# A change to a kernel

A Trainium2 kernel in Tile for eight cores. Each change is traced through the code before it is run; then its result is given, and at the end why.

## The inputs

From the reference program:

~~~python
kernel_name = 'mk_adj_resnorm_d4_adj_r2_0f46ea'
~~~

The reference program's inputs, by name, type and shape, before any split over the cores:

~~~text
x: bfloat16 [32, 256, 128]
adj: bfloat16 [256, 256]
L0_gnn_bias_in: bfloat16 [256, 128]
L0_gnn_bias_out: bfloat16 [256, 128]
L0_gnn_gate_w_in: bfloat16 [128, 1]
L0_gnn_gate_b_in: bfloat16 [256, 1]
L0_gnn_gate_w_out: bfloat16 [128, 1]
L0_gnn_gate_b_out: bfloat16 [256, 1]
L0_gnn_loop_gate: bfloat16 [128, 1]
L1_gnn_W1: bfloat16 [256, 128]
L1_gnn_b1: bfloat16 [256]
L1_gnn_g1: bfloat16 [256]
L1_gnn_be1: bfloat16 [256]
L1_gnn_W2: bfloat16 [128, 256]
L1_gnn_b2: bfloat16 [128]
L1_gnn_g2: bfloat16 [128]
L1_gnn_be2: bfloat16 [128]
L2_gnn_W: bfloat16 [128, 128]
L2_gnn_a: bfloat16 [256, 1]
L3_gnn_Wg0: bfloat16 [128, 128]
L3_gnn_bg0: bfloat16 [128]
L3_gnn_Wg1: bfloat16 [128, 128]
L3_gnn_bg1: bfloat16 [128]
L3_gnn_Wih: bfloat16 [4, 512, 128]
L3_gnn_Whh: bfloat16 [4, 512, 128]
L3_gnn_bih: bfloat16 [4, 512]
L3_gnn_bhh: bfloat16 [4, 512]
~~~

## The kernel

This version passes the check below.

~~~python
import numpy as np
import ml_dtypes
import concourse.bass as bass
import concourse.tile as tile
from concourse import mybir
from concourse.libnrt import ArmIdentity
from concourse.replica_groups import get_dma_mask_from_physical
F32 = mybir.dt.float32
BF = mybir.dt.bfloat16
ACTF = mybir.ActivationFunctionType
ALU = mybir.AluOpType
AX = mybir.AxisListType
P = 128
B, N, D = 4, 256, 128
EPS = 1e-5
NEG = -1.0e30
GROUPS = [list(range(8))]
def input_shard_spec():
    return {"x": (("core_a", "core_b", "hbm"), None, None)}
def _sel_consts():
    out = np.zeros((40, 6), np.float32)
    for r in range(8):
        for k, col in enumerate((0, 2, 1, 3, 3)):
            out[r * 5 + k, col] = 1.0 / 8
        for k, w in enumerate((0.5, 0.5, 0.5 / 512, 0.5)):
            out[r * 4 + k, 4 + k % 2] = w / 8
    return out
def kernel(tc, ins, outs):
    nc = tc.nc
    out = outs[0][:, :, :]
    ins = {k: v[tuple(slice(None) for _ in v.shape)] for k, v in ins.items()}
    V, S, T, G = nc.vector, nc.scalar, nc.tensor, nc.gpsimd
    mm = T.matmul
    id_dram = nc.inline_tensor(np.eye(P, dtype=np.float32).astype(ml_dtypes.bfloat16), name="eye")
    sel_dram = nc.inline_tensor(_sel_consts(), name="sel")
    with tc.sbuf_pool(name="const", bufs=1) as cp, tc.sbuf_pool(name="work", bufs=2) as wp:
        def ct(shape, dt, name):
            return cp.tile(shape, dt, name=name)
        x_sb = ct([P, B, 2, D], BF, "x_sb")
        ident_t = ct([P, P], BF, "ident")
        ident = ident_t[:]
        adj_sb = ct([P, 2, N], BF, "adj_sb")
        gw = ct([P, 3], BF, "gw")
        gb = ct([P, 3, 2], BF, "gb")
        bio = ct([P, 2, 2, D], BF, "bio")
        ones = ct([P, 512], BF, "ones")
        for h, q in enumerate((nc.sync, nc.scalar)):
            q.dma_start(out=x_sb[:, 2 * h : 2 * h + 2].rearrange("p b c d -> p b (c d)"), in_=ins["x"][2 * h : 2 * h + 2].rearrange("b (p c) d -> p b (c d)", c=2))
        nc.gpsimd.dma_start(out=ident, in_=id_dram[:, :])
        nc.sync.dma_start(out=adj_sb[:].rearrange("p c m -> p (c m)"), in_=ins["adj"].rearrange("(p c) m -> p (c m)", c=2))
        S.preload_act_table_set("natural_log_exp_and_others")
        V.memset(gb[:], 0.0)
        V.memset(ones[:], 1.0)
        lb = ct([P, 16, D], BF, "lb")
        V.memset(lb[:], 0.0)
        mean_t = ct([P, P], BF, "meanm")
        meanm = mean_t[:]
        V.memset(meanm, 1.0 / P)
        epst = ct([P, 3], F32, "epst")
        V.memset(epst[:, 0:1], EPS)
        V.memset(epst[:, 1:2], 1.0)
        V.memset(epst[:, 2:3], (EPS / D) ** 0.5)
        eps_c, one_c = epst[:, 0:1], epst[:, 1:2]
        mhalf = ct([P, 8], F32, "mhalf")
        V.memset(mhalf[:], -0.5)
        for k, io in enumerate(("in", "out")):
            nc.gpsimd.dma_start(out=gb[:, k, :], in_=ins["L0_gnn_gate_b_" + io].rearrange("(p c) o -> p (c o)", c=2))
        for k, nm in enumerate(("L0_gnn_gate_w_in", "L0_gnn_gate_w_out", "L0_gnn_loop_gate")):
            (nc.sync if k == 1 else nc.scalar).dma_start(out=gw[:, k : k + 1], in_=ins[nm])
        for k, io in ((1, "out"), (0, "in")):
            nc.sync.dma_start(out=bio[:, k].rearrange("p c d -> p (c d)"), in_=ins["L0_gnn_bias_" + io].rearrange("(p c) d -> p (c d)", c=2))
        w1 = ct([P, 2, D], BF, "w1")
        nc.sync.dma_start(out=w1[:], in_=ins["L1_gnn_W1"].rearrange("(k h) d -> h k d", k=2))
        w2 = ct([P, 2, P], BF, "w2")
        nc.sync.dma_start(out=w2[:].rearrange("o k h -> o (k h)"), in_=ins["L1_gnn_W2"])
        sel = ct([40, 6], F32, "sel")
        nc.gpsimd.dma_start(out=sel[:], in_=sel_dram[:, :])
        prm = ct([8, P], BF, "prm")
        nc.gpsimd.dma_start(out=prm[0:2, :], in_=ins["L2_gnn_a"].rearrange("(k d) o -> k (d o)", k=2))
        nc.gpsimd.dma_start(out=prm[2:4, :], in_=ins["L1_gnn_g1"].rearrange("(k d) -> k d", k=2))
        nc.sync.dma_start(out=prm[4:6, :], in_=ins["L1_gnn_be1"].rearrange("(k d) -> k d", k=2))
        nc.sync.dma_start(out=prm[6:7, :], in_=ins["L1_gnn_g2"].rearrange("(k d) -> k d", k=1))
        nc.sync.dma_start(out=prm[7:8, :], in_=ins["L1_gnn_be2"].rearrange("(k d) -> k d", k=1))
        wl2 = ct([P, D], BF, "wl2")
        nc.sync.dma_start(out=wl2[:], in_=ins["L2_gnn_W"])
        wih = ct([P, 16, D], BF, "wih")
        whh = ct([P, 16, D], BF, "whh")
        for w, nm in ((wih, "L3_gnn_Wih"), (whh, "L3_gnn_Whh")):
            nc.sync.dma_start(out=w[:], in_=ins[nm].rearrange("l (g h) d -> h (l g) d", g=4))
        wg = ct([P, 2, D], BF, "wg")
        bg = ct([P, 2, D], BF, "bg")
        for k in range(2):
            nc.sync.dma_start(out=wg[:, k], in_=ins[f"L3_gnn_Wg{k}"])
            nc.sync.dma_start(out=bg[:, k], in_=ins[f"L3_gnn_bg{k}"].rearrange("(k d) -> k d", k=1).to_broadcast([P, D]))
        for k, nm in enumerate(("L3_gnn_bih", "L3_gnn_bhh")):
            nc.sync.dma_start(out=lb[k : k + 1].rearrange("k l d -> k (l d)"), in_=ins[nm].rearrange("(k l) d -> k (l d)", k=1))
        cenm_t = ct([P, P], BF, "cenm")
        cenm = cenm_t[:]
        V.tensor_scalar(cenm, ident, -1.0 / P, None, ALU.add)
        identf_t = ct([P, P], F32, "identf")
        identf = identf_t[:]
        V.tensor_copy(identf, ident)
        cenmf_t = ct([P, P], F32, "cenmf")
        cenmf = cenmf_t[:]
        V.tensor_scalar(cenmf, ident, -1.0 / P, None, ALU.add)
        sel4, sel2 = sel[0:40, 0:4], sel[0:32, 4:6]
        every1 = ct([40, P], F32, "every1")
        every2 = ct([32, P], F32, "every2")
        def rsqrt(dst, src, shift):
            S.activation(dst, src, ACTF.Ln, bias=shift)
            S.activation(dst, dst, ACTF.Exp, scale=-0.5)
        fl = lambda t: t.rearrange("d b c p -> d (b c p)")
        GR = range(2)
        ET = mybir.EngineType
        order = tc.manual_schedule(engines={ET.PE, ET.Activation, ET.DVE, ET.Pool})
        order.__enter__()
        BANK = 2048
        taken = []
        with tc.psum_pool(name="pp1", bufs=7) as pp:
            def pst(dt=F32, cols=512):
                taken.append(len(taken) % 7)
                return pp.tile([P, cols], dt, tag="ps", name="ps", bufs=7, offset=0)
            def warm(n, cols=512):
                pt = pp.tile([P, 512], F32, tag="warm", name="warm", bufs=1, offset=7 * BANK)
                for i in range(n):
                    mm(pt[:, 0:cols], lhsT=ones[:, 0:P], rhs=ones[:, 0:cols], start=True, stop=True)
            def allreduce(rows, k, every, sel, fill):
                ps = pst()
                for i, (stat, rhs) in enumerate(rows):
                    mm(ps[:k, 0:P], lhsT=stat, rhs=rhs, start=(i == 0), stop=(i == len(rows) - 1))
                row = wp.tile([k, P], F32, name=f"strow{k}")
                V.tensor_copy(row[:], ps[:k, 0:P])
                with tc.collective(replica_groups=GROUPS, shared_outs=[every[:]], sems=1) as cc:
                    (recv,) = cc.sems
                    inc = cc.remote_dma_broadcast_einops(every[:], row[:], remote_sem=recv, repeat="R k c -> S (R k) c")
                    fill()
                    cc.wait_inc(recv, inc, acquire=[every[:]])
                ps2 = pst()
                mm(ps2[:, 0 : sel.shape[1]], lhsT=every[:], rhs=sel, start=True, stop=True)
                return ps2
            warm(5)
            dneg = wp.tile([P, 2, P], BF, name="dneg")
            for c in range(2):
                V.scalar_tensor_tensor(dneg[:, c, :], adj_sb[:, c, c::2], -1.0, ident, ALU.mult, ALU.mult)
            xT = ct([P, B, 2, P], BF, "xT")
            for h in range(2):
                px = pst(BF, 512)
                px4 = px[:].rearrange("d (b c p) -> d b c p", b=2, c=2)
                for b in range(2):
                    for c in range(2):
                        T.transpose(px4[:, b, c, :], x_sb[:, 2 * h + b, c, :], ident)
                (V.tensor_copy if h else S.copy)(xT[:, 2 * h : 2 * h + 2].rearrange("d b c p -> d (b c p)"), px[:])
            pa = pst(BF, 512)
            pa4 = pa[:].rearrange("q (cm cn p) -> q cm cn p", cm=2, cn=2)
            for cm in range(2):
                for cn in range(2):
                    T.transpose(pa4[:, cm, cn, :], adj_sb[:, cn, cm::2], ident)
            pg = pst()
            pg4 = pg[:, 0:24].rearrange("p (k b c) -> p k b c", k=3, b=B)
            for b in range(B):
                mm(pg4[:, :, b, :], lhsT=ident, rhs=gb[:], start=(b == 0), stop=False)
            for b in range(B):
                for c in range(2):
                    mm(pg4[:, :, b, c], lhsT=xT[:, b, c, :], rhs=gw[:], start=False, stop=(b == B - 1 and c == 1))
            gt = wp.tile([P, 3, B, 2], F32, name="gt")
            gtf = gt[:].rearrange("p k b c -> p (k b c)")
            S.activation(gtf, pg[:, 0:24], ACTF.Exp, scale=-1.0)
            adjT = ct([P, 2, 2, P], BF, "adjT")
            V.tensor_copy(adjT[:].rearrange("q a b p -> q (a b p)"), pa[:])
            adj4 = adjT[:].rearrange("q a b p -> q (a b) p")
            adjf = [adjT[:, cm].rearrange("q c p -> q (c p)") for cm in range(2)]
            eye2 = ident.unsqueeze(1).to_broadcast([P, 2, P])
            pd = pst()
            for cm in range(2):
                mm(pd[:, 0:N].rearrange("q (c p) -> q p c", c=2), lhsT=ones[:, 0:P], rhs=adj_sb[:, cm, :].rearrange("q (p c) -> q p c", c=2), start=(cm == 0), stop=False)
            for cm in range(2):
                mm(pd[:, 0:N], lhsT=ones[:, 0:P], rhs=adjf[cm], start=False, stop=False)
            mm(pd[:, 0:N], lhsT=ones[:, 0:P], rhs=dneg[:].rearrange("q c p -> q (c p)"), start=False, stop=False)
            for c in range(2):
                for cm in range(2):
                    mm(pd[:, N + c : N + c + 1], lhsT=adj_sb[:, cm, c::2], rhs=ones[:, 0:1], start=False, stop=False)
                for cm in range(2):
                    mm(pd[:, N + c : N + c + 1], lhsT=adjT[:, cm, c, :], rhs=ones[:, 0:1], start=False, stop=False)
                mm(pd[:, N + c : N + c + 1], lhsT=dneg[:, c, :], rhs=ones[:, 0:1], start=False, stop=(c == 1))
            pys = []
            for c in range(2):
                py = pst()
                for cm in range(2):
                    mm(py[:].rearrange("p (b d) -> p b d", b=B), lhsT=adjT[:, cm, c, :], rhs=x_sb[:, :, cm, :], start=(cm == 0), stop=(cm == 1))
                pys.append(py)
            gs = wp.tile([P, 4, B, 2], F32, name="gs")
            V.tensor_scalar(gtf, gtf, 1.0, None, ALU.add)
            V.reciprocal(gs[:, 0:3].rearrange("p k b c -> p (k b c)"), gtf)
            V.tensor_tensor(out=gs[:, 3], in0=gs[:, 0], in1=gs[:, 1], op=ALU.add)
            an = wp.tile([P, 2, 2, P], BF, name="an")
            for cm in range(2):
                G.tensor_copy(an[:, cm, 1 - cm, :], adjT[:, cm, 1 - cm, :])
            dinv = ct([P, 2 * P + 2], F32, "dinv")
            dinv3 = dinv[:, 0:N].rearrange("q (c p) -> q c p", c=2)
            def gate(k, c):
                return gs[:, k, :, c : c + 1].to_broadcast([P, B, D])
            tt = [[wp.tile([P, B, D], BF, name=f"t{k}") for k in range(4)] for c in range(2)]
            pms = [pst() for c in range(2)]
            pw = pst(BF, 512)
            w12T = ct([P, 4, P], BF, "w12T")
            for c in range(2):
                t1, t2, t3, t4 = tt[c]
                G.tensor_tensor(out=t4[:], in0=bio[:, 1, c : c + 1, :].to_broadcast([P, B, D]), in1=gate(1, c), op=ALU.mult)
                for b in range(B):
                    S.activation(t2[:, b, :], x_sb[:, b, c, :], ACTF.Copy, scale=gs[:, 2, b, c : c + 1])
                if c == 1:
                    rsqrt(dinv[:], pd[:, 0 : N + 2], one_c)
                (G if c else V).tensor_tensor(out=t3[:], in0=bio[:, 0, c : c + 1, :].to_broadcast([P, B, D]), in1=gate(0, c), op=ALU.mult)
                V.tensor_tensor(out=t1[:], in0=pys[c][:].rearrange("p (b d) -> p b d", b=B), in1=gate(3, c), op=ALU.mult)
                for i, t in enumerate((t4, t1, t2, t3) if c else (t3, t4, t2, t1)):
                    mm(pms[c][:], lhsT=ident, rhs=t[:].rearrange("p b d -> p (b d)"), start=(i == 0), stop=(i == 3))
                if c == 0:
                    for k in range(2):
                        T.transpose(pw[:, k * P : (k + 1) * P], w1[:, k, :], ident)
                        T.transpose(pw[:, (2 + k) * P : (3 + k) * P], w2[:, k, :], ident)
            warm(4)
            pprm = pst(BF, 512)
            T.transpose(pprm[:, 0:8], prm[:], ident[0:8, 0:8])
            T.transpose(pprm[:, P : 2 * P], wl2[:], ident)
            prmF = ct([P, 8], F32, "prmF")
            wa = ct([P, 2], BF, "wa")
            prmT = wp.tile([P, 2], BF, name="prmT")
            wl2T = wp.tile([P, P], BF, name="wl2T")
            S.copy(w12T[:].rearrange("q k p -> q (k p)"), pw[:])
            G.tensor_tensor(out=an[:].rearrange("q a b p -> q (a b) p")[:, 0::3, :], in0=adj4[:, 0::3, :], in1=eye2, op=ALU.add)
            ahat = ct([P, 2, 2, P], BF, "ahat")
            anD = wp.tile([P, 2, 2, P], F32, name="anD")
            ars = ct([P, 2], F32, "ars")
            arsb = ct([P, 2], BF, "arsb")
            for cm in range(2):
                G.tensor_tensor(out=anD[:, cm], in0=an[:, cm], in1=dinv3, op=ALU.mult)
            def scale_rows(cm):
                S.activation(ahat[:, cm].rearrange("q c p -> q (c p)"), anD[:, cm].rearrange("q c p -> q (c p)"), ACTF.Copy, scale=dinv[:, N + cm : N + cm + 1], accum_out=ars[:, cm : cm + 1])
            asum = ct([P, 2, P], BF, "asum")
            maskr = ct([P, 2, 2, P], BF, "maskr")
            G.tensor_tensor(out=asum[:], in0=adjT[:, 0], in1=adjT[:, 1], op=ALU.add)
            x1 = ct([P, B, 2, D], BF, "x1")
            vs = [wp.tile([P, B, D], BF, name="v") for c in range(2)]
            mvs = [wp.tile([P, B, 2], F32, name="mv") for c in range(2)]
            rss = [wp.tile([P, B], F32, name="rs") for c in range(2)]
            nms = [wp.tile([P, B], F32, name="nm") for c in range(2)]
            def apply1(c, bs, eng):
                for b in bs:
                    if eng is S:
                        S.activation(x1[:, b, c, :], vs[c][:, b, :], ACTF.Identity, bias=nms[c][:, b : b + 1], scale=rss[c][:, b : b + 1])
                    else:
                        V.tensor_scalar(x1[:, b, c, :], vs[c][:, b, :], mvs[c][:, b, 0:1], rss[c][:, b : b + 1], ALU.subtract, ALU.mult)
            for c in range(2):
                v = vs[c]
                V.scalar_tensor_tensor(v[:], pms[c][:].rearrange("p (b d) -> p b d", b=B), 0.0, x_sb[:, :, c, :], ALU.max, ALU.add)
                if c == 1:
                    V.scalar_tensor_tensor(nms[0][:], mvs[0][:, :, 0], -1.0, rss[0][:], ALU.mult, ALU.mult)
                    scale_rows(0)
                    apply1(0, (0, 1), S)
                st = wp.tile([P, B, 6], F32, name="st")
                for b in range(B):
                    V.bn_stats(st[:, b, :], v[:, b, :])
                for b in range(B):
                    V.bn_aggr(mvs[c][:, b, :], st[:, b, :])
                rsqrt(rss[c][:], mvs[c][:, :, 1], eps_c)
            apply1(0, (2, 3), V)
            scale_rows(1)
            G.tensor_scalar(arsb[:], ars[:], 1.0 / (B * N), None, ALU.mult)
            V.tensor_copy(prmF[:], pprm[:, 0:8])
            V.tensor_copy(prmT[:], pprm[:, 0:2])
            V.tensor_copy(wl2T[:], pprm[:, P : 2 * P])
            apply1(1, (0,), V)
            V.scalar_tensor_tensor(nms[1][:], mvs[1][:, :, 0], -1.0, rss[1][:], ALU.mult, ALU.mult)
            apply1(1, (3,), S)
            apply1(1, (1, 2), V)
            aggT = ct([P, B, N], BF, "aggT")
            z = [[None, None], [None, None]]
            st1 = wp.tile([P, 2, 6], F32, name="st1")
            paggs = [pst() for b in range(B)]
            psm = pst()
            for cm in range(2):
                for b in range(B):
                    if cm == 0 and b == 3:
                        warm(2)
                    mm(paggs[b][:, 0:N], lhsT=x1[:, b, cm, :], rhs=ahat[:, cm].rearrange("q c p -> q (c p)"), start=(cm == 0), stop=(cm == 1))
            for b in range(B):
                (V.tensor_copy if b % 2 else S.copy)(aggT[:, b], paggs[b][:, 0:N])
            stat1 = wp.tile([P, 5], F32, name="stat1")
            magg = wp.tile([P, 5], BF, name="magg")
            G.memset(stat1[:], 0.0)
            G.memset(magg[:], 0.0)
            junk = wp.tile([P, 512], BF, name="junk")
            for h in range(2):
                for k in range(2):
                    z[k][h] = pst()
                for i in range(2):
                    for k in range(2):
                        mm(z[k][h][:, i * N : (i + 1) * N], lhsT=w12T[:, k, :], rhs=aggT[:, 2 * h + i], start=(i == 0), stop=(i == 1))
                V.bn_stats(st1[:, h, :], z[0][h][:])
                S.activation(junk[:], z[1][h][:], ACTF.Square, scale=(B * N) ** -0.5, accum_out=stat1[:, 3 + h : 4 + h])
                if h == 0:
                    for cm in range(2):
                        for b in range(B):
                            mm(psm[:, 0:1], lhsT=x1[:, b, cm, :], rhs=arsb[:, cm : cm + 1], start=(cm == 0 and b == 0), stop=(cm == 1 and b == B - 1))
                    V.tensor_copy(magg[:, 2:3], psm[:, 0:1])
            V.bn_aggr(stat1[:, 0:2], st1[:].rearrange("p h s -> p (h s)"))
            V.scalar_tensor_tensor(stat1[:, 1:2], stat1[:, 0:1], stat1[:, 0:1], stat1[:, 1:2], ALU.mult, ALU.add)
            wihT = ct([P, 16, P], BF, "wihT")
            whhT = ct([P, 16, P], BF, "whhT")
            def spare():
                return pp.tile([P, 512], BF, tag="warm", name="spare", bufs=1, offset=7 * BANK)
            def lstm_weights(src, dst, q, eng, tile=None):
                pt = tile or pst(BF, 512)
                for i in range(4):
                    T.transpose(pt[:, i * P : (i + 1) * P], src[:, 4 * q + i, :], ident)
                eng(dst[:, 4 * q : 4 * q + 4].rearrange("d g h -> d (g h)"), pt)
            x1T = ct([P, B, N], BF, "x1T")
            def x1_T(h, eng):
                px = pst(BF, 512)
                px4 = px[:].rearrange("d (b c p) -> d b c p", b=2, c=2)
                for b in range(2):
                    for c in range(2):
                        T.transpose(px4[:, b, c, :], x1[:, 2 * h + b, c, :], ident)
                eng(x1T[:, 2 * h : 2 * h + 2].rearrange("d b n -> d (b n)"), px[:])
            for h in range(2):
                x1_T(h, S.copy)
            lstm_weights(wih, wihT, 0, S.copy, spare())
            def fill1():
                pwa = pst()
                mm(pwa[:, 0:2], lhsT=wl2T[:], rhs=prmT[:], start=True, stop=True)
                V.tensor_copy(wa[:], pwa[:, 0:2])
                for c in range(2):
                    V.tensor_scalar(maskr[:, c].rearrange("p c q -> p q c"), adj_sb[:, c, :].rearrange("p (q c) -> p q c", c=2), 0.0, NEG, ALU.is_equal, ALU.mult)
                warm(2)
            psc = [[None, None] for g in GR]
            pcs = []
            def fill2():
                for g in GR:
                    pc = pst()
                    mm(pc[:].rearrange("d (b n) -> d b n", b=2), lhsT=cenm, rhs=x1T[:, g::2, :], start=True, stop=False)
                    pcs.append(pc)
                lstm_weights(wih, wihT, 3, S.copy, spare())
                lstm_weights(whh, whhT, 1, lambda d, s_: S.copy(d, s_[:]))
            def masks(g):
                for ci in range(2):
                    psc[g][ci] = pst()
                    mm(psc[g][ci][:].rearrange("p (b j) -> p b j", b=2), lhsT=ident, rhs=maskr[:, ci : ci + 1].rearrange("p a c q -> p a (c q)").to_broadcast([P, 2, N]), start=True, stop=False)
            def bn_rs(ps, k, gamma):
                m2 = wp.tile([P, k], F32, name=f"m2_{k}")
                for i in range(k):
                    V.tensor_scalar(m2[:, i : i + 1], ps[:, i : i + 1], ps[:, i : i + 1], ps[:, k + i : k + i + 1], ALU.mult, ALU.subtract)
                rs = wp.tile([P, k], F32, name=f"rs_{k}")
                S.activation(rs[:], m2[:], ACTF.Ln, bias=eps_c, scale=-1.0)
                S.activation(rs[:], rs[:], ACTF.Exp, scale=-0.5)
                mg = wp.tile([P, k], F32, name=f"mg_{k}")
                V.tensor_tensor(out=mg[:], in0=ps[:, 0:k], in1=gamma, op=ALU.mult)
                return rs, mg
            rs1, mg1 = bn_rs(allreduce([(magg[:], w12T[:, 1, :]), (stat1[:], identf)], 5, every1, sel4, fill1), 2, prmF[:, 2:4])
            nmg1 = wp.tile([P, 1], F32, name="nmg1")
            V.tensor_scalar(nmg1[:], mg1[:, 0:1], -1.0, None, ALU.mult)
            t1c = wp.tile([P, 1], F32, name="t1c")
            S.activation(t1c[:], nmg1[:], ACTF.Identity, bias=prmF[:, 4:5], scale=rs1[:, 0:1])
            s1c = wp.tile([P, 2], F32, name="s1c")
            V.tensor_tensor(out=s1c[:], in0=rs1[:], in1=prmF[:, 2:4], op=ALU.mult)
            u1 = wp.tile([P, 2], F32, name="u1")
            V.tensor_scalar(u1[:, 1:2], mg1[:, 1:2], rs1[:, 1:2], prmF[:, 5:6], ALU.mult, ALU.subtract)
            hid = ct([P, 2, B * N], BF, "hid")
            o2 = ct([P, B * N], BF, "o2")
            st2 = wp.tile([P, 2, 6], F32, name="st2")
            stat2 = wp.tile([P, 4], F32, name="stat2")
            warm(4)
            wpt = {}
            for q in (1, 2):
                lstm_weights(wih, wihT, q, lambda d, s_: wpt.update({q: s_}), spare() if q == 1 else None)
            parts = ((0, 512), (512, 768), (768, 1024))
            for lo, hi in parts:
                S.activation(hid[:, 0, lo:hi], z[0][lo // 512][:, lo % 512 : lo % 512 + hi - lo], ACTF.Relu, bias=t1c[:], scale=s1c[:, 0:1])
            for lo, hi in parts:
                V.tensor_scalar(hid[:, 1, lo:hi], z[1][lo // 512][:, lo % 512 : lo % 512 + hi - lo], s1c[:, 1:2], u1[:, 1:2], ALU.mult, ALU.max)
            pos = []
            for i, (lo, hi) in enumerate(parts):
                po = pst()
                for k in range(2):
                    mm(po[:, 0 : hi - lo], lhsT=w12T[:, 2 + k, :], rhs=hid[:, k, lo:hi], start=(k == 0), stop=(k == 1))
                if i:
                    V.bn_stats(st2[:, i - 1, :], po[:, 0 : hi - lo])
                pos.append(po)
            S.activation(o2[:, 0:512], pos[0][:], ACTF.Copy, accum_out=stat2[:, 2:3])
            S.activation(junk[:], pos[0][:], ACTF.Square, scale=512 ** -0.5, accum_out=stat2[:, 3:4])
            S.copy(wihT[:, 4:8].rearrange("d g h -> d (g h)"), wpt[1][:])
            for (lo, hi), po in list(zip(parts, pos))[1:]:
                S.copy(o2[:, lo:hi], po[:, 0 : hi - lo])
            S.copy(wihT[:, 8:12].rearrange("d g h -> d (g h)"), wpt[2][:])
            V.bn_aggr(stat2[:, 0:2], st2[:].rearrange("p h s -> p (h s)"))
            V.scalar_tensor_tensor(stat2[:, 1:2], stat2[:, 0:1], stat2[:, 0:1], stat2[:, 1:2], ALU.mult, ALU.add)
            ps2 = allreduce([(stat2[:], identf)], 4, every2, sel2, fill2)
            late = []
            for src, dst, q in ((whh, whhT, 2), (whh, whhT, 3)):
                lstm_weights(src, dst, q, lambda d, s_: late.append((d, s_[:])))
            rs2, mg2 = bn_rs(ps2, 1, prmF[:, 6:7])
            nmg2 = wp.tile([P, 1], F32, name="nmg2")
            V.tensor_scalar(nmg2[:], mg2[:], -1.0, None, ALU.mult)
            cs2 = ct([P, P], BF, "cs2")
            V.tensor_scalar(cs2[:], cenm, rs2[:, 0:1], prmF[:, 6:7], ALU.mult, ALU.mult)
            u2 = wp.tile([P, 1], F32, name="u2")
            V.tensor_scalar(u2[:], nmg2[:], rs2[:, 0:1], prmF[:, 7:8], ALU.mult, ALU.add)
            x2T = [ct([P, 2, 2, P], BF, f"x2T{g}") for g in GR]
            x3T = [ct([P, 2, 2, P], BF, f"x3T{g}") for g in GR]
            hT = [ct([P, 2, N], BF, f"hT{g}") for g in GR]
            sq = [wp.tile([P, 512], BF, name="sq") for g in GR]
            pvs = []
            S.copy(*late[0])
            o2b = o2[:].rearrange("d (b n) -> d b n", b=B)
            pcb = [pc[:].rearrange("d (b n) -> d b n", b=2) for pc in pcs]
            mm(pcb[0], lhsT=cs2[:], rhs=o2b[:, 0::2, :], start=False, stop=True)
            mm(ps2[:, 4:5], lhsT=cenmf, rhs=u2[:], start=True, stop=True)
            mm(pcb[1], lhsT=cs2[:], rhs=o2b[:, 1::2, :], start=False, stop=True)
            shift2 = wp.tile([P, 1], F32, name="shift2")
            V.tensor_copy(shift2[:], ps2[:, 4:5])
            def shifted(g, c, eng):
                d, s_ = fl(x2T[g][:])[:, c * N : (c + 1) * N], pcs[c][:, g * N : (g + 1) * N]
                if eng is S:
                    S.activation(d, s_, ACTF.Identity, bias=shift2[:])
                else:
                    V.tensor_scalar(d, s_, shift2[:], None, ALU.add)
            shifted(0, 0, S)
            shifted(0, 1, V)
            shifted(1, 0, S)
            masks(0)
            pwhs, pxs = [None, None], [None, None]
            S.copy(*late[1])
            def rows(g):
                pwhs[g] = pst()
                pxs[g] = pst(BF, 512) if g else spare()
                for k in range(4):
                    mm(pwhs[g][:, k * P : (k + 1) * P], lhsT=x2T[g][:, k // 2, k % 2, :], rhs=wl2[:], start=True, stop=True)
                for k in range(4):
                    T.transpose(pxs[g][:, k * P : (k + 1) * P], x2T[g][:, k // 2, k % 2, :], ident)
            rs2n = [wp.tile([P, 4], F32, name="rs2n") for g in GR]
            s2n = [wp.tile([P, 4], BF, name="s2n") for g in GR]
            s18 = [wp.tile([P, 4], F32, name="s18") for g in GR]
            def score_terms(g):
                pv2 = pvs[g][:, 4:12].rearrange("p (k t) -> p k t", t=2)
                V.tensor_tensor(out=s2n[g][:], in0=pv2[:, :, 1], in1=rs2n[g][:], op=ALU.mult)
                V.scalar_tensor_tensor(s18[g][:], pv2[:, :, 0], 0.8, rs2n[g][:], ALU.mult, ALU.mult)
            biases = [[wp.tile([P, 4], F32, name=f"smb{k}") for k in range(2)] for g in GR]
            whs = [wp.tile([P, 4, D + 1], BF, name="wh") for g in GR]
            x2r = [wp.tile([P, 4, D], BF, name="x2r") for g in GR]
            mxs = [wp.tile([P, 2, 2], F32, name="mx") for g in GR]
            def scores(g, cis=range(2)):
                for ci in cis:
                    pc = psc[g][ci]
                    for k in range(4):
                        mm(pc[:, k * P : (k + 1) * P], lhsT=s2n[g][:, k : k + 1].to_broadcast([P, P]), rhs=ident, start=False, stop=(k == 3))
            def row_max(g, ci):
                V.tensor_reduce(mxs[g][:, :, ci], psc[g][ci][:].rearrange("p (b j) -> p b j", b=2), AX.X, ALU.max)
            def maxima(g, cis):
                c = slice(cis[0], 4, 3 - len(cis))
                mx = mxs[g][:].rearrange("p b c -> p (b c)")[:, c]
                s1 = s18[g][:, c]
                mn = wp.tile([P, 2 * len(cis)], F32, name="mn")
                mp = wp.tile([P, 2 * len(cis)], F32, name="mp")
                V.scalar_tensor_tensor(mn[:], mx, -0.2, s1, ALU.mult, ALU.add)
                V.scalar_tensor_tensor(mp[:], mx, -1.0, s1, ALU.mult, ALU.subtract)
                V.scalar_tensor_tensor(biases[g][0][:, c], mx, -1.0, mn[:], ALU.mult, ALU.min)
                V.scalar_tensor_tensor(biases[g][1][:, c], mx, -0.2, mp[:], ALU.mult, ALU.min)
            def scaled(g, dst, src, eng, ks=range(4)):
                if eng is S:
                    for k in ks:
                        S.activation(dst[:, k, :], src[:, k, :], ACTF.Copy, scale=rs2n[g][:, k : k + 1])
                else:
                    c = slice(ks[0], ks[-1] + 1)
                    V.tensor_tensor(out=dst[:, c], in0=src[:, c], in1=rs2n[g][:, c].unsqueeze(2).to_broadcast([P, len(ks), D]), op=ALU.mult)
            def scale_wh(g, eng, ks):
                if ks[0] == 0:
                    G.memset(whs[g][:, :, D : D + 1], 1.0)
                scaled(g, whs[g][:, :, 0:D], pwhs[g][:].rearrange("p (k o) -> p k o", k=4), eng, ks)
            def scale_x2(g, eng, ks=range(4)):
                scaled(g, x2r[g][:], pxs[g][:].rearrange("p (k o) -> p k o", k=4), eng, ks)
            exs = {}
            def soft(g, b, cis=range(2), ks=range(2)):
                if (g, b) not in exs:
                    exs[g, b] = [wp.tile([P, 2, N], BF, name=f"ex{k}", bufs=4) for k in range(3)]
                ex = exs[g, b]
                for ci in cis:
                    for k in ks:
                        S.activation(ex[k][:, ci, :], psc[g][ci][:, b * N : (b + 1) * N], ACTF.Exp, bias=biases[g][k][:, 2 * b + ci : 2 * b + ci + 1], scale=(1.0, 0.2)[k])
            def larger(g, b, eng=V):
                ex = exs[g, b]
                eng.tensor_tensor(out=ex[2][:], in0=ex[0][:], in1=ex[1][:], op=ALU.max)
            def flip(g, b):
                pt = pst(BF, 512)
                pt4 = pt[:].rearrange("j (a c i) -> j a c i", a=2, c=2)
                for ci in range(2):
                    for cj in range(2):
                        T.transpose(pt4[:, cj, ci, :], exs[g, b][2][:, ci, cj * P : (cj + 1) * P], ident)
                exs[g, b] = pt
            vv = [wp.tile([P, 4, D], F32, name="v3") for g in GR]
            mv3 = [wp.tile([P, 4, 2], F32, name="mv3") for g in GR]
            def attend(g, b, copy=V.tensor_copy):
                pT = wp.tile([P, 2, 2, P], BF, name="pT")
                copy(pT[:].rearrange("j a c i -> j (a c i)"), exs[g, b][:])
                pv = pst()
                pv3 = pv[:, 0 : 2 * (D + 1)].rearrange("p (c o) -> p c o", c=2)
                for ci in range(2):
                    for cj in range(2):
                        mm(pv3[:, ci, :], lhsT=pT[:, cj, ci, :], rhs=whs[g][:, 2 * b + cj, :], start=(cj == 0), stop=(cj == 1))
                exs[g, b] = pv3
            def residual(g, b):
                pv3 = exs[g, b]
                rsm = wp.tile([P, 2], F32, name="rsm")
                st = wp.tile([P, 2, 6], F32, name="st3")
                V.reciprocal(rsm[:], pv3[:, :, D])
                for ci in range(2):
                    k = 2 * b + ci
                    V.scalar_tensor_tensor(vv[g][:, k, :], pv3[:, ci, 0:D], rsm[:, ci : ci + 1], x2r[g][:, k, :], ALU.mult, ALU.add)
                for ci in range(2):
                    V.bn_stats(st[:, ci, :], vv[g][:, 2 * b + ci, :])
                for ci in range(2):
                    V.bn_aggr(mv3[g][:, 2 * b + ci, :], st[:, ci, :])
            x3 = [ct([P, 2, 2, D], BF, f"x3r{g}") for g in GR]
            rs3 = [wp.tile([P, 4], F32, name="rs3") for g in GR]
            nm3 = [wp.tile([P, 4], F32, name="nm3") for g in GR]
            def norm3_scale(g, b, bias=True):
                k = slice(2 * b, 2 * b + 2)
                G.tensor_scalar(rs3[g][:, k], mv3[g][:, k, 1], EPS, None, ALU.add)
                if bias:
                    G.tensor_scalar(nm3[g][:, k], mv3[g][:, k, 0], -1.0, None, ALU.mult)
                G.tensor_tensor(out=rs3[g][:, k], in0=rs3[g][:, k], in1=mhalf[:, 0:2], op=ALU.pow)
                if bias:
                    G.tensor_tensor(out=nm3[g][:, k], in0=nm3[g][:, k], in1=rs3[g][:, k], op=ALU.mult)
            def norm3(g, engines):
                mv, rs, nm = mv3[g], rs3[g], nm3[g]
                for k, eng in engines:
                    if eng is S:
                        S.activation(x3[g][:, k // 2, k % 2, :], vv[g][:, k, :], ACTF.Identity, bias=nm[:, k : k + 1], scale=rs[:, k : k + 1])
                    else:
                        eng.tensor_scalar(x3[g][:, k // 2, k % 2, :], vv[g][:, k, :], mv[:, k, 0:1], rs[:, k : k + 1], ALU.subtract, ALU.mult)
            agg = {}
            def halves(apart):
                t = [pst() for i in range(1 + apart)]
                return [t[b][:, 0:N] if apart else t[0][:, b * N : (b + 1) * N] for b in range(2)]
            def agg_part(g, src, name, b, copy, apart=False):
                if b == 0:
                    agg[g, name] = wp.tile([P, 2, 2, P], BF, name=name)
                    agg[g, name, "ps"] = halves(apart)
                pa = agg[g, name, "ps"][b]
                for cm in range(2):
                    mm(pa, lhsT=src[:, b, cm, :], rhs=adjf[cm], start=(cm == 0), stop=(cm == 1))
                if copy:
                    copy(agg[g, name][:, b].rearrange("d c p -> d (c p)"), pa)
            def aggregate(g, src, name, copies, apart=False):
                for b in range(2):
                    agg_part(g, src, name, b, None, apart)
                for b in range(2):
                    copies[b](agg[g, name][:, b].rearrange("d c p -> d (c p)"), agg[g, name, "ps"][b])
            s_relu = lambda d, s_: S.activation(d, s_, ACTF.Relu)
            v_relu = lambda d, s_: V.tensor_scalar(d, s_, 0.0, None, ALU.max)
            def bias0(g, apart=False):
                ph = halves(apart)
                for b in range(2):
                    for c in range(2):
                        mm(ph[b][:, c * D : (c + 1) * D], lhsT=asum[:, c, :], rhs=bg[:, 0, :], start=(c == 0 and (apart or b == 0)), stop=False)
                agg[g, "c0"] = ph, apart
            def conv0(g, relus):
                ph, apart = agg[g, "c0"]
                h1 = wp.tile([P, 2, 2, D], BF, name="h1")
                for b in range(2):
                    for c in range(2):
                        mm(ph[b][:, c * D : (c + 1) * D], lhsT=agg[g, "a1"][:, b, c, :], rhs=wg[:, 0, :], start=False, stop=(c == 1 and (apart or b == 1)))
                for b in range(2):
                    relus[b](h1[:, b].rearrange("p c o -> p (c o)"), ph[b])
                agg[g, "h1"] = h1
            def bias1(g, apart=False):
                ph = halves(apart)
                for b in range(2):
                    mm(ph[b], lhsT=bg[:, 1, :], rhs=asum[:].rearrange("q c p -> q (c p)"), start=(apart or b == 0), stop=False)
                agg[g, "c1"] = ph, apart
            def conv1(g, bs=range(2)):
                ph, apart = agg[g, "c1"]
                for b in bs:
                    mm(ph[b], lhsT=wg[:, 1, :], rhs=agg[g, "a2"][:, b].rearrange("d c p -> d (c p)"), start=False, stop=(apart or b == 1))
            def relu1(g, b, relu):
                src = agg[g, "c1"][0][b]
                relu(hT[g][:, b].rearrange("d (p c) -> d c p", c=2), src.rearrange("d (c p) -> d c p", c=2))
            def x3_T(g, px):
                for k in range(4):
                    T.transpose(px[:, k * P : (k + 1) * P], x3[g][:, k % 2, k // 2, :], ident)
                V.tensor_copy(fl(x3T[g][:]), px[:])
            I_, F_, G_, O_ = range(4)
            class Step:
                def __init__(self, tiles, g, p, t, b=0, nb=2, q=None):
                    self.tiles, self.g, self.p, self.t, self.nb = tiles, g, p, t, nb
                    nw = N // p
                    lo, hi = (0, nw) if q is None else (q * nw // 2, (q + 1) * nw // 2)
                    self.n = nb * (hi - lo)
                    self.xv = hT[g][:, b : b + nb, t + lo * p : t + p * (hi - 1) + 1 : p]
                def bias_part(self):
                    one_bank, views = self.tiles()
                    self.ga, self.gb = views
                    if self.t == 0:
                        self.slots = [(G_, self.ga[:, 0]), (O_, self.gb[:, 0]), (I_, self.gb[:, 1])]
                        self.firsts, self.ends = ((0,), (2,)) if one_bank else ((0, 1), (0, 2))
                    else:
                        self.slots = [(G_, self.ga[:, 0]), (O_, self.ga[:, 1]), (I_, self.gb[:, 0]), (F_, self.gb[:, 1])]
                        self.firsts, self.ends = (0, 2), (1, 3)
                    for i, (s, t) in enumerate(self.slots):
                        mm(t[:, 0 : self.n], lhsT=lb[:, 4 * (self.p - 1) + s, :], rhs=ones[:, 0 : self.n], start=(i in self.firsts), stop=False)
                def x_part(self):
                    for i, (s, t) in enumerate(self.slots):
                        mm(t[:, 0 : self.n].rearrange("h (b w) -> h b w", b=self.nb), lhsT=wihT[:, 4 * (self.p - 1) + s, :], rhs=self.xv, start=False, stop=(self.t == 0 and i in self.ends))
                def h_part(self, prev):
                    for i, (s, t) in enumerate(self.slots):
                        mm(t[:, 0 : self.n], lhsT=whhT[:, 4 * (self.p - 1) + s, :], rhs=prev.hn[:, 0 : self.n], start=False, stop=(i in self.ends))
                def gates(self, prev=None):
                    n = self.n
                    self.sg = wp.tile([P, 3, 256], BF, name="sg", bufs=4)
                    self.cg = prev.cn if prev else wp.tile([P, 2, 256], BF, name="cg", bufs=6)
                    S.activation(self.cg[:, 0, 0:n], self.ga[:, 0, 0:n], ACTF.Tanh)
                    k = 0 if self.t == 0 else 1
                    S.activation(self.sg[:, k : k + 2, 0:n], self.gb[:, :, 0:n], ACTF.Sigmoid)
                def out_gate(self):
                    if self.t > 0:
                        S.activation(self.sg[:, 0, 0 : self.n], self.ga[:, 1, 0 : self.n], ACTF.Sigmoid)
                def products(self):
                    n = self.n
                    self.cn = wp.tile([P, 2, 256], BF, name="cg", bufs=6)
                    if self.t == 0:
                        V.tensor_tensor(out=self.cn[:, 1, 0:n], in0=self.sg[:, 1, 0:n], in1=self.cg[:, 0, 0:n], op=ALU.mult)
                    else:
                        self.pr = wp.tile([P, 2, 256], BF, name="prd", bufs=4)
                        V.tensor_tensor(out=self.pr[:, :, 0:n], in0=self.sg[:, 1:3, 0:n], in1=self.cg[:, :, 0:n], op=ALU.mult)
                def cell(self):
                    n = self.n
                    if self.t > 0:
                        V.tensor_tensor(out=self.cn[:, 1, 0:n], in0=self.pr[:, 0, 0:n], in1=self.pr[:, 1, 0:n], op=ALU.add)
                def tanh_c(self):
                    self.tch = wp.tile([P, 256], BF, name="tch", bufs=4)
                    S.activation(self.tch[:, 0 : self.n], self.cn[:, 1, 0 : self.n], ACTF.Tanh)
                def hidden(self):
                    n, nb = self.n, self.nb
                    if self.t == self.p - 1:
                        V.tensor_tensor(out=self.xv, in0=self.sg[:, 0, 0:n].rearrange("h (b w) -> h b w", b=nb), in1=self.tch[:, 0:n].rearrange("h (b w) -> h b w", b=nb), op=ALU.mult)
                    else:
                        self.hn = wp.tile([P, 256], BF, name="hn", bufs=4)
                        V.tensor_tensor(out=self.hn[:, 0:n], in0=self.sg[:, 0, 0:n], in1=self.tch[:, 0:n], op=ALU.mult)
            VC, SC = V.tensor_copy, S.copy
            for g in GR:
                f = fl(x2T[g][:])
                for lo, hi in ((0, N), (N, 2 * N)) if g == 0 else ((0, 2 * N),):
                    V.tensor_tensor(out=sq[g][:, lo:hi], in0=f[:, lo:hi], in1=f[:, lo:hi], op=ALU.mult)
                if g == 0:
                    shifted(1, 1, V)
                pv = pst()
                for k in range(4):
                    mm(pv[:, 4 + 2 * k : 6 + 2 * k], lhsT=f[:, k * P : (k + 1) * P], rhs=wa[:], start=(k == 0), stop=False)
                for k in range(4):
                    mm(pv[:, k : k + 1], lhsT=sq[g][:, k * P : (k + 1) * P], rhs=meanm[:, 0:1], start=False, stop=(k == 3))
                rsqrt(rs2n[g][:], pv[:, 0:4], eps_c)
                pvs.append(pv)
                if g == 0:
                    rows(0)
                    scale_wh(0, S, (0, 1))
            score_terms(0)
            scores(0)
            rows(1)
            masks(1)
            scale_x2(0, V)
            scale_wh(0, S, (2, 3))
            scale_wh(1, S, (0, 1))
            row_max(0, 0)
            maxima(0, (0,))
            score_terms(1)
            row_max(0, 1)
            maxima(0, (1,))
            scores(1)
            soft(0, 0, (0,))
            soft(0, 1, (0,), (0,))
            soft(0, 0, (1,))
            soft(0, 1, (0,), (1,))
            soft(0, 1, (1,))
            row_max(1, 0)
            scale_wh(1, V, (2, 3))
            larger(0, 0)
            row_max(1, 1)
            warm(4)
            flip(0, 0)
            warm(2)
            attend(0, 0, SC)
            maxima(1, (0, 1))
            larger(0, 1)
            scale_x2(1, V, (0, 1))
            soft(1, 0, (0,))
            flip(0, 1)
            warm(2)
            soft(1, 0, (1,), (0,))
            attend(0, 1, SC)
            residual(0, 0)
            norm3_scale(0, 0)
            soft(1, 0, (1,), (1,))
            soft(1, 1)
            S.preload_act_table_set("sigmoid_and_others")
            larger(1, 0)
            flip(1, 0)
            residual(0, 1)
            norm3_scale(0, 1)
            warm(4)
            larger(1, 1)
            flip(1, 1)
            attend(1, 0)
            scale_x2(1, V, (2, 3))
            attend(1, 1)
            residual(1, 0)
            norm3(0, [(0, S), (1, S), (2, S), (3, G)])
            norm3_scale(1, 0, False)
            aggregate(0, x3[0], "a1", (SC, SC))
            bias0(0)
            residual(1, 1)
            norm3_scale(1, 1, False)
            norm3(1, [(0, V), (1, V)])
            bias0(1, True)
            bias1(0)
            conv0(0, (s_relu, s_relu))
            x3_T(0, pp.tile([P, 512], BF, tag="xt", name="xt", bufs=1, offset=7 * BANK))
            norm3(1, [(2, V), (3, V)])
            aggregate(0, agg[0, "h1"], "a2", (SC, SC))
            agg_part(1, x3[1], "a1", 0, SC, True)
            conv1(0)
            relu1(0, 0, s_relu)
            relu1(0, 1, s_relu)
            def one_bank():
                v = pst()[:].rearrange("p (a s n) -> p a s n", a=2, s=2)
                return True, (v[:, 0], v[:, 1])
            def a_bank_each():
                return False, [pst()[:].rearrange("p (s n) -> p s n", s=2) for k in range(2)]
            def a_bank_each_7():
                t = [pp.tile([P, 512], F32, tag="f7", name="f7", bufs=1, offset=7 * BANK), pst()]
                return False, [v[:].rearrange("p (s n) -> p s n", s=2) for v in t]
            first = [Step(one_bank, 0, 1, 0, 0, 1, q) for q in range(2)] + [Step(a_bank_each if g else a_bank_each_7, g, 1, 0, b, 1) for g, b in ((0, 1), (1, 0), (1, 1))]
            def first_gates(k):
                first[k].gates()
                first[k].products()
            def first_end(k):
                first[k].tanh_c()
                first[k].hidden()
            agg_part(1, x3[1], "a1", 1, VC, True)
            for k in range(2):
                first[k].bias_part()
            first[0].x_part()
            conv0(1, (v_relu, v_relu))
            first[1].x_part()
            first_gates(0)
            first[2].bias_part()
            first[1].gates()
            agg_part(1, agg[1, "h1"], "a2", 0, VC, True)
            first[1].products()
            first_end(0)
            first[2].x_part()
            first[2].gates()
            agg_part(1, agg[1, "h1"], "a2", 1, VC, True)
            bias1(1, True)
            conv1(1, (0,))
            first[3].bias_part()
            relu1(1, 0, s_relu)
            first[2].products()
            conv1(1, (1,))
            relu1(1, 1, v_relu)
            first[3].x_part()
            first_end(1)
            first_end(2)
            first[4].bias_part()
            first[4].x_part()
            first_gates(3)
            first_gates(4)
            first_end(3)
        out5 = out.rearrange("(r g b) (q k) d -> (b q) r g (k d)", g=2, b=2, k=4)
        with tc.psum_pool(name="pp2", bufs=1, reuse_waits="tile") as pp:
            banks = [7, *taken[-7:]]
            turn = []
            def bank(tag, k, shape):
                return pp.tile(shape, F32, tag=f"{tag}{k}", name=tag, bufs=1, offset=banks[k] * BANK)
            def two_banks():
                turn.append(len(turn) % 3)
                return False, [bank("gp", 2 * turn[-1] + k, [P, 2, 256]) for k in range(2)]
            steps = [[Step(two_banks, g, p, t) for p in range(2, 5) for t in range(p)] for g in GR]
            A, BB = steps
            K = len(A)
            def ahead(st):
                if st:
                    st.bias_part()
                    if st.t > 0:
                        st.x_part()
            def rest(st, prev):
                if st:
                    if st.t > 0:
                        st.h_part(prev)
                    else:
                        st.x_part()
            nxt = lambda seq, k: seq[k] if k < K else None
            A[0].bias_part()
            A[0].x_part()
            BB[0].bias_part()
            A[1].bias_part()
            A[1].x_part()
            xt1 = pp.tile([P, 512], BF, tag="xt", name="xt", bufs=1, offset=banks[7] * BANK)
            pfs = [bank("pf", 6 + g, [P, 512]) for g in GR]
            def final_products(g, src, nodes):
                for r in nodes:
                    lhsT = src[g][:, r % 2, :, r // 2 :: 2] if src is x3T else src[g][:, :, r::4]
                    mm(pfs[g][:, r * P : (r + 1) * P], lhsT=lhsT, rhs=cenm, start=(src is x3T and r in (0, 3)), stop=(src is hT and r in (2, 3)))
            sums = [wp.tile([P, 4], F32, name="va") for g in GR]
            gath = [ct([P, 8, 4 * D], BF, f"gath{g}") for g in GR]
            fins = [t[:, 0, :] for t in gath]
            def square(g, r):
                sq = wp.tile([P, D], F32, name="sqf")
                S.activation(sq[:], pfs[g][:, r * P : (r + 1) * P], ACTF.Square, bias=epst[:, 2:3], scale=D**-0.5, accum_out=sums[g][:, r : r + 1])
            stf = [wp.tile([P, 3, 6], F32, name="stf") for g in GR]
            def stats(g, r):
                V.bn_stats(stf[g][:, r, :], pfs[g][:, r * P : (r + 1) * P])
            def variances(g, lo, hi):
                mvf = wp.tile([P, 3, 2], F32, name="mvf")
                for r in range(lo, hi):
                    V.bn_aggr(mvf[:, r, :], stf[g][:, r, :])
                V.tensor_scalar(sums[g][:, lo:hi], mvf[:, lo:hi, 1], EPS, None, ALU.add)
            def keep_warm(n):
                for i in range(n):
                    mm(pfs[1][:], lhsT=ones[:, 0:P], rhs=ones[:], start=True, stop=True)
            def power(g, lo, hi):
                va = sums[g][:, lo:hi]
                G.tensor_tensor(out=va, in0=va, in1=mhalf[:, lo:hi], op=ALU.pow)
            def scale(g, lo, hi):
                src, dst = (t[:, lo * P : hi * P].rearrange("p (k d) -> p k d", d=P) for t in (pfs[g], fins[g]))
                V.tensor_tensor(out=dst, in0=src, in1=sums[g][:, lo:hi].unsqueeze(2).to_broadcast([P, hi - lo, P]), op=ALU.mult)
            ARM_OF = {arm.logical: arm for arm in (ArmIdentity(k, n=128) for k in range(128))}
            def deliver(g, h):
                cols = slice(3 * D, 4 * D) if h else slice(0, 3 * D)
                pair = slice(2 * h * D, 2 * (h + 1) * D)
                recv = cc.sems[2 * g + h]
                for arm in tc.SwitchCoreId([ET.Pool, ET.SP], n=128):
                    rank = arm.logical % 8
                    root = ARM_OF[arm.logical - rank]
                    mask = lambda a: get_dma_mask_from_physical(a.pa.phys, root.pa.phys)
                    if rank:
                        cc.remote_dma(gath[g][:, rank, cols], gath[g][:, 0, cols], remote_sem=recv, pid=root.pa.pnc, routing_id=root.pa.rid, dma_engine_mask=mask(arm))
                    else:
                        if (g, h) == (0, 0):
                            cc.wait_entry_barrier(synchronizes=[])
                        inc = sum(bin(mask(ARM_OF[arm.logical + r])).count("1") for r in range(1, 8))
                        cc.wait_inc(recv, inc, acquire=[gath[g][:, 1:8, cols]])
                        nc.sync.dma_start(out=out5[:, :, g, pair], in_=gath[g][:, :, pair])
            gather = tc.collective(replica_groups=GROUPS, shared_outs=[t[:] for t in gath], sems=4)
            cc = gather.__enter__()
            beside = {
                (0, "b"): [lambda: stats(0, 0)],
                (1, "c"): [lambda: stats(0, 1), lambda: variances(0, 0, 2)],
                (1, "t"): [lambda: square(0, 2), lambda: power(0, 0, 3)],
                (1, "a"): [lambda: stats(1, 0)],
                (1, "b"): [lambda: scale(0, 0, 3), lambda: deliver(0, 0)],
                (2, "c"): [lambda: variances(1, 0, 1)],
                (2, "t"): [lambda: square(1, 1), lambda: square(1, 2), lambda: power(1, 0, 3)],
                (2, "b"): [lambda: scale(1, 0, 3), lambda: deliver(1, 0)],
            }
            for k in range(K):
                a, b = A[k], BB[k]
                pa_ = A[k - 1] if a.t else None
                pb_ = BB[k - 1] if b.t else None
                bprev = BB[k - 1] if k else first[-1]
                an_, bn_ = nxt(A, k + 1), nxt(BB, k + 1)
                def more(place):
                    for f in beside.get((a.t, place), ()) if a.p == 4 else ():
                        f()
                a.gates(pa_)
                a.products()
                bprev.tanh_c()
                bprev.hidden()
                if k:
                    ahead(an_)
                if a.t == 0 and k:
                    bn_.bias_part()
                rest(b, pb_)
                a.cell()
                a.out_gate()
                more("c")
                if a.t and bn_:
                    bn_.bias_part()
                more("t")
                a.tanh_c()
                a.hidden()
                rest(an_, a)
                if not k:
                    x3_T(1, xt1)
                    bn_.bias_part()
                if bn_ and bn_.t:
                    bn_.x_part()
                if a.p == 2:
                    keep_warm(2)
                if a.p == 3 and a.t < 2:
                    final_products(a.t, x3T, range(3))
                if a.p == 4 and a.t == 0:
                    final_products(0, hT, range(3))
                    final_products(1, hT, range(3))
                more("a")
                b.gates(pb_)
                b.products()
                b.cell()
                more("b")
                b.out_gate()
                more("o")
            final_products(0, x3T, [3])
            final_products(0, hT, [3])
            square(0, 3)
            BB[K - 1].tanh_c()
            power(0, 3, 4)
            BB[K - 1].hidden()
            final_products(1, x3T, [3])
            final_products(1, hT, [3])
            scale(0, 3, 4)
            square(1, 3)
            deliver(0, 1)
            power(1, 3, 4)
            scale(1, 3, 4)
            deliver(1, 1)
            gather.__exit__(None, None, None)
        order.__exit__(None, None, None)
~~~

## The check

Each version is built for the chip and then run in the instruction-level simulator with its race detector on. The run must end, and the outputs must be finite and agree with the reference within bounds. A version can fail by a data race, a semaphore race, a deadlock, NaN or inf, wrong values, a read of memory that it has not written, or a refusal by the build. The simulator fills memory that was never written with NaN and refuses most reads of bytes that still belong to an earlier tile. Tile gives a tile its slot at its first write; tiles of one tag take their slots in the order in which the code first writes them, while other ready work may be reordered; a deadlock over slots is found when the kernel is built.

## Change 1, to the kernel above

~~~diff
--- before.py
+++ after.py
@@ -887,8 +887,9 @@
                 a.tanh_c()
                 a.hidden()
                 rest(an_, a)
+                if k == 1:
+                    x3_T(1, xt1)
                 if not k:
-                    x3_T(1, xt1)
                     bn_.bias_part()
                 if bn_ and bn_.t:
                     bn_.x_part()
~~~

### Trace

1. The diff has one hunk, in the `for k in range(K)` loop. It takes `x3_T(1, xt1)` out of `if not k:` and puts it under a new `if k == 1:` just above. `bn_.bias_part()` stays at k = 0. Touched: four PE transposes into PSUM tile `xt1` (tag "xt", `offset=banks[7] * BANK`), one VectorE copy to `x3T[1]`, and their place relative to the other writers of that bank. No shape or semaphore is edited.

2. Loop trips. `steps` runs p = 2, 3, 4 with t in range(p), so K = 2 + 3 + 4 = 9. k = 0 is (p 2, t 0), k = 1 is (2, 1), k = 2..4 are (3, 0..2), k = 5..8 are (4, 0..3). The move is therefore one trip later, still within p = 2.

3. Does `x3T[1]` still arrive before its first reader? Readers are `final_products(a.t, x3T, range(3))` under `a.p == 3 and a.t < 2`. Node set g = 1 is reached at a.t = 1, k = 3, with node 3 after the loop. The copy `V.tensor_copy(fl(x3T[g][:]), px[:])` at k = 1 comes earlier in the code. Its sources `x3[1]` are finished in the pp1 block by `norm3(1, [(2, V), (3, V)])`. The data flow closes.

4. Which tiles lie on the bank of `xt1`? `banks = [7, *taken[-7:]]` has eight entries. `taken` counts modulo 7, so its last seven entries are 0..6 in some rotation, and the eight banks are distinct. The gate tiles use `2 * turn[-1] + k`, indices 0..5. `pfs = [bank("pf", 6 + g, [P, 512]) for g in GR]` puts `pfs[0]` on `banks[6]` and `pfs[1]` on `banks[7]`. So `pfs[1]` (tag pf7, 512 fp32 = 2048 bytes) and `xt1` (512 bf16 = 1024 bytes) both start at `banks[7] * BANK` and overlap for 1024 bytes per partition. Only one can own those bytes at a time.

5. Who writes first before the change? At k = 0 `x3_T(1, xt1)` comes ahead of `if a.p == 2: keep_warm(2)`. `xt1` takes the bank, VectorE copies it out, and that is its last access. Then `mm(pfs[1][:], lhsT=ones[:, 0:P], rhs=ones[:], start=True, stop=True)` is the first write of `pfs[1]`, which can wait for a release depending only on earlier instructions. That closes.

6. Who writes first after the change? At k = 0 the x3_T call is skipped, and `keep_warm(2)` still runs since a.p = 2. Its matmul is now the first write of `pfs[1]`, which takes `banks[7]`. At k = 1 the four `T.transpose(px[:, k * P : (k + 1) * P], ...)` into `xt1` are its first write and need the bank released by `pfs[1]`.

7. When is `pfs[1]` released? Only after all its accessors. Those include `keep_warm(2)` at k = 1, which follows x3_T in the same trip; `final_products(1, x3T, range(3))` at k = 3; `final_products(1, hT, range(3))` at k = 5; `stats(1, 0)`, the squares and `scale(1, 0, 3)` in the p = 4 trips; and after the loop `final_products(1, x3T, [3])`, `square(1, 3)` and `scale(1, 3, 4)`.

8. Can those be issued ahead of the transposes? `order = tc.manual_schedule(engines={ET.PE, ET.Activation, ET.DVE, ET.Pool})` is open until `order.__exit__`, so PE keeps the written order. The k = 1 transposes stand in front of the later `pfs[1]` matmuls on PE. Even with reordering, `final_products(1, x3T, ...)` reads `x3T[1]`, which exists only after the copy out of `xt1`. The cycle is: `xt1` transposes wait for release of `pfs[1]`; that release waits for `final_products(1, x3T, ...)`; that waits for `x3T[1]`; that waits for the `xt1` transposes.

9. Could the `tile()` calls, with `xt1` made before `pfs`, save the order? No: the slot goes with the first write, and step 6 shows `pfs[1]` writing first. Different tags do not help either, since the explicit offsets name the same bytes.

10. Remaining places. `bn_.bias_part()` at k = 0 is still called once for BB[1], since the `a.t and bn_` call needs a.t > 0. At k = 1 the new call sits after `rest(an_, a)`, touching none of the gate banks 0..5. Both close.

11. The cycle of step 8 holds on every schedule and arises at slot assignment, before any value is computed. A lost or mixed value in the bank would need the write to proceed, which it cannot. The forecast is a deadlock over the bank, found at the build.

Verdict before the run: it deadlocks (chance of passing: 3 in 100).

### Result

The version deadlocked.

~~~text
concourse.bass_interp.DeadlockException: Deadlock detected!
Tile xt_1052 (needed by I-1133, InstMatmult from kernel.py::588) is waiting for a slot of tag 'xt' (without tag= or offset=, a tile's tag is its name) of pool 'pp2' (bufs=1); live tiles on the bytes of that tag's free slots: pf_1054.
If tiles on the same bytes must be live at the same time, give one of them other bytes, for example with offset= or a larger ring window.
Core 0, ins I-1134, InstMatmult from kernel.py::588 deadlocked waiting for instruction I-1133, InstMatmult from kernel.py::588 to start in instruction I-1134
Core 0, ins I-1135, InstMatmult from kernel.py::588 deadlocked waiting for instruction I-1133, InstMatmult from kernel.py::588 to start in instruction I-1135
Core 0, ins I-1137, InstTensorCopy from kernel.py::589 deadlocked waiting for instruction I-1133, InstMatmult from kernel.py::588 to complete in instruction I-1137
Core 0, ins I-1137, InstTensorCopy from kernel.py::589 deadlocked waiting for instruction I-1135, InstMatmult from kernel.py::588 to complete in instruction I-1137
Core 0, ins I-1137, InstTensorCopy from kernel.py::589 deadlocked waiting for instruction I-1136, InstMatmult 
~~~

## Trying a fix

Steps 6 to 8 found it: at k = 0 `keep_warm(2)` writes pf_1054 (`pfs[1]`) before the four transposes (I-1133 to I-1136, line 588) write xt_1052; line 589's copy I-1137 waits behind them. The message is cut off. The k = 0 warming needs other bytes.

~~~diff
--- before.py
+++ after.py
@@ -823,7 +823,7 @@
                     V.bn_aggr(mvf[:, r, :], stf[g][:, r, :])
                 V.tensor_scalar(sums[g][:, lo:hi], mvf[:, lo:hi, 1], EPS, None, ALU.add)
-            def keep_warm(n):
+            def keep_warm(n, g):
                 for i in range(n):
-                    mm(pfs[1][:], lhsT=ones[:, 0:P], rhs=ones[:], start=True, stop=True)
+                    mm(pfs[g][:], lhsT=ones[:, 0:P], rhs=ones[:], start=True, stop=True)
             def power(g, lo, hi):
                 va = sums[g][:, lo:hi]
@@ -895,5 +895,5 @@
                     bn_.x_part()
                 if a.p == 2:
-                    keep_warm(2)
+                    keep_warm(2, k)
                 if a.p == 3 and a.t < 2:
                     final_products(a.t, x3T, range(3))
~~~

At k = 0 the warming fills `pfs[0]` on `banks[6]`; `xt1` then owns `banks[7]` first and is copied out before `keep_warm(2, 1)`. The earlier claim on `banks[6]` waits only for the `pp1` tiles on those bytes, written before the loop. `final_products(0, x3T, range(3))` at k = 2 starts its group afresh over the warming data. The matmul count and PSUM space stay equal. The remaining risk is an unforeseen wait in the fixed engine order. Chance of passing: 93 in 100.

The patched version passed the check.

The run confirms that with the k = 0 warming on `pfs[0]`, the build and the simulated check go through; the patched version was not run on a chip. The patch cures the fault and keeps the whole change. It gives up only the later first write of `pfs[0]`: its bank is claimed at k = 0 instead of at k = 2, and no other tile of the second pool lies there. No other place needs mending.

## Why change 1 failed

The check's rules decide the case: a tile takes its slot at its first write, so two tiles on the same bytes must live one after the other. Before the change, `x3_T(1, xt1)` at k = 0 stood ahead of `keep_warm(2)`. `xt1` was therefore written and copied out before `pfs[1]` began its long life, which ends with `scale(1, 3, 4)` after the loop.

On a chip. The build stops while the instructions are being ordered, so no program exists and nothing reaches a chip.

The trace in hindsight. The forecast of a deadlock was right, and steps 6 and 8 decided it. A recount gives K = 2 + 3 + 4 = 9, eight distinct entries in `banks`, gate tiles on indices 0 to 5, and an overlap of 512 × 2 = 1024 bytes per partition.

The result bears out step 9: separate tags and an earlier `tile()` call did not save the order. The patched version shows the other side of step 7: the `keep_warm` call at k = 1 may stay on `pfs[1]`, because it follows the transposes, and only the one at k = 0 had to leave those bytes.

To carry over. When a write to a tile is moved later, list every tile whose explicit offset covers the same bytes, and check that none of them gets its first write ahead of the moved one while its own later uses depend on that write or stand behind it in the fixed order of an engine.
